# Two attention layers, a quantized gated feed-forward and routed experts

A Trainium2 kernel in raw Bass, and a series of changes to it. Each change is traced through the code, then its result is given.

The kernel runs attention layers over 16 key/value heads, a gated feed-forward and a mixture of experts, with the token state kept in `core.x`. In the attention loop each turn handles one key/value head and walks `n` row blocks, 32 when `nq` is 2 and 16 when it is 1. The tensor engine issues projections, scores, transposes, value matmuls and output projections; the vector engine reduces scores and adds results into `x`. The scalar engine takes exponentials and copies PSUM out, and Pool computes the low halves of the weights, projections and `V` that are split in two. Counted semaphores such as `scored`, `maxed`, `exped`, `turned`, `p_hi`, `p_lo`, `valued`, `o_copied`, `out_done` and `added` order the engines, and on Pool a `before` wait chains each operation to its predecessor.

## The inputs

The reference program's inputs, by name, type and shape:

~~~text
L0_attn_inputs: float32 [2, 1024, 128]
L0_attn_W_qkv: float32 [128, 4096]
L0_attn_W_out: float32 [2048, 128]
L0_ffn_w_gate: int32 [384, 128]
L0_ffn_w_up: int32 [384, 128]
L0_ffn_w_down: int32 [128, 384]
L1_attn_Wq: float32 [128, 1024]
L1_attn_Wk: float32 [128, 1024]
L1_attn_Wv: float32 [128, 1024]
L1_attn_Wo: float32 [1024, 128]
L1_attn_bo: float32 [128]
L1_ffn_gate_w: float32 [8, 128]
L1_ffn_w1: float32 [8, 128, 128]
L1_ffn_b1: float32 [8, 128]
L1_ffn_w2: float32 [8, 128, 128]
L1_ffn_b2: float32 [8, 128]
~~~

## The kernel

This version passes the check below. Parts that the changes do not touch are left out, as marked.

~~~python
import numpy as np
import concourse.bass as bass
from concourse import mybir
from contextlib import ExitStack
F32 = mybir.dt.float32
F32R = mybir.dt.float32r
I32 = mybir.dt.int32
ALU = mybir.AluOpType
ACT = mybir.ActivationFunctionType
AX = mybir.AxisListType
P = 128
C = 128
BATCH = 2
SEQ = 1024
TOK = BATCH * SEQ
NT = TOK // P
QT = SEQ // P
D = 64
KVH = 16
FH = 384
E = 8
CAP = int(1.25 * TOK / E)
EPS = 1e-5
MASKED = -1e34
LANES = 4
def alibi_slopes(n):
    base = 2.0 ** (-2.0 ** (-(np.log2(n) - 3)))
    return (base ** np.arange(1, n + 1, dtype=np.float32)).astype(np.float32)
class Core:
    def __init__(self, nc, ctx):
        self.nc = nc
        def sb(name, shape, dt=F32):
            return ctx.enter_context(nc.sbuf_tensor(name, shape, dt))
        def ps(name, cols):
            return ctx.enter_context(nc.psum_tensor(name, [P, cols], F32))
# ... lines 36 to 43 left out
def wait_apart(eng, sem, value, passed):
    wait(eng, sem, value)
    if not isinstance(value, int):
        eng.sem_inc(passed, 1)
def wait(eng, sem, value):
    if isinstance(value, int) and value <= 0:
        return
    eng.wait_ge(sem, value)
class Norm:
    def __init__(self, core, ctx, name, exact):
        nc = core.nc
        self.core, self.exact = core, exact
        def sb(n, shape, dt=F32):
            return ctx.enter_context(nc.sbuf_tensor(f"{name}_{n}", shape, dt))
        def sem(n):
            return ctx.enter_context(nc.semaphore(f"{name}_{n}"))
# ... lines 60 to 75 left out
    STEPS = NT // LANES
# ... lines 77 to 79 left out
        def then(ins):
            n[0] += 1
            ins.then_inc(self.dve_done, 1)
            dve.wait_ge(self.dve_done, n[0])
        def wide(ap):
            return ap.unsqueeze(2).broadcast_to([P, LANES, C])
# ... lines 86 to 110 left out
    def scalar(self, act, hi=None):
        nc = self.core.nc
        for g in range(self.STEPS):
            s = slice(g * LANES, (g + 1) * LANES)
            act.wait_ge(self.var_ready, g + 1)
            nc.scalar.activation(self.std[:, s], self.var[:, s], ACT.Sqrt).then_inc(self.std_ready, 1)
        for g in range(self.STEPS):
            act.wait_ge(self.turned, g + 1)
            out = self.xT if self.exact else hi
            nc.scalar.activation(out[:, g * 512:(g + 1) * 512], self.core.TP[g % 2][:], ACT.Copy)\
                .then_inc(self.rounded, 1)
    def tensor(self, pe):
        nc = self.core.nc
        for g in range(self.STEPS):
            pe.wait_ge(self.xn_ready, g + 1)
            if g >= 2:
                pe.wait_ge(self.rounded if self.exact else self.split, g - 1)
            for n in range(LANES):
                last = nc.tensor.transpose(self.core.TP[g % 2][:, n * P:(n + 1) * P],
                                           self.xn[:, g * LANES + n, :], self.core.ident[:])
            last.then_inc(self.turned, 1)
class Attention:
    def __init__(self, core, ctx, name, nq, w_q, w_k, w_out, slopes):
# ... lines 134 to 136 left out
        self.alibi = slopes is not None
        self.n = 2 * nq * QT
        self.groups = self.n // 4
        self.chunks = 12 * self.n // QT
        self.parts = 1 + nq
        self.proj = 2 * self.parts
        def sb(n, shape, dt=F32):
            return ctx.enter_context(nc.sbuf_tensor(f"{name}_{n}", shape, dt))
        def sem(n):
            return ctx.enter_context(nc.semaphore(f"{name}_{n}"))
        self.xh = sb("xh", [P, TOK], F32R)
        self.xl = sb("xl", [P, TOK], F32R)
        self.V = sb("V", [P, NT, KVH * D])
# ... lines 150 to 154 left out
    def loop_memory(self, ctx):
        nc, name, nq = self.core.nc, self.name, self.nq
        def sb(n, shape, dt=F32):
            return ctx.enter_context(nc.sbuf_tensor(f"{name}_{n}", shape, dt))
        def sem(n):
            return ctx.enter_context(nc.semaphore(f"{name}_{n}"))
# ... lines 161 to 200 left out
        self.added = sem("added")
    def place(self, s):
        s %= self.n
        return s // (self.nq * QT), (s // QT) % self.nq, s % QT
    def first_chunk(self, s):
        t = s % QT
        return (s // QT) * 12 + (t if t < 4 else 4 + 2 * (t - 4))
    def score_banks(self, s):
        first = self.first_chunk(s) % 4
        return self.core.scores[:, first * 512:first * 512 + (s % QT + 1) * P]
    def scores_free(self, s):
        users = [k for k in range(s - 4, s)
                 if {c % 4 for c in range(self.first_chunk(k), self.end_chunk(k))}
                 & {c % 4 for c in range(self.first_chunk(s), self.end_chunk(s))}]
        return max(users) + 1
    def end_chunk(self, s):
        return self.first_chunk(s) + (1 if s % QT < 4 else 2)
    def at(self, i, per_turn, count):
        return i * per_turn + count
    def projections(self, s, last):
        half = self.n // 2
        phase, k = s // half, s % half
        if s >= self.n or (phase == 1 and last):
            return None
        at = [0, 1, 5, 8, 9, 13] if self.nq == 2 else [0, 1, 3, 5]
        return (1 - phase, at.index(k)) if k in at else None
    def steps(self, first, last):
        for s in range(self.n + (5 if last else 0)):
            def live(k):
                return k < self.n and (k >= 0 or not first)
            yield s, live
    def part_of(self, b, m):
        part, cols = m // 2, slice((m % 2) * 512, (m % 2) * 512 + 512)
        return part, cols
    def sync(self, sp):
        w_q, w_k, w_out, nq = self.w_q, self.w_k, self.w_out, self.nq
        def load(j):
            if not isinstance(j, int) or j > 0:
                sp.wait_ge(self.w_lo, j)
            sp.dma_start(self.raw_qk[:, 0, :], w_k[:, bass.ds(j * D, D)]).then_inc(self.qk_loaded, 16)
            sp.dma_start(self.raw_qk[:, 1:1 + nq, :],
                         w_q[:, bass.ds(j * (nq * D), nq * D)].rearrange("c (h d) -> c h d", d=D))\
                .then_inc(self.qk_loaded, 16)
            if not isinstance(j, int) or j > 0:
                sp.wait_ge(self.w_o_ready, j)
            rows = w_out[bass.ds(j * (nq * D), nq * D), :].rearrange("(h d) c -> d h c", d=D)
            for half in range(2):
                sp.dma_start(self.raw_out[half * D:(half + 1) * D, :, :], rows)\
                    .then_inc(self.out_loaded, 16)
        load(0)
        with sp.Fori(1, KVH) as j:
            load(j)
    def gpsimd(self, pool):
        nc, n, nq = self.core.nc, self.n, self.nq
        PJ = 2 * self.proj
        def w_lo(j, before):
            wait(pool, *before)
            wait(pool, self.w_hi, j + 1)
            wait(pool, self.qk_loaded, (j + 1) * 32)
            for twice in range(2):
                last = nc.gpsimd.tensor_tensor(self.w_proj[:, :, 1, twice, :], self.raw_qk[:],
                                               self.w_proj[:, :, 0, twice, :].bitcast(F32), ALU.subtract)
            last.then_inc(self.w_lo, 1)
            return self.w_lo, j + 1
        def v_lo(j, b, count, before):
            wait(pool, *before)
            wait(pool, self.v_hi, count)
            nc.gpsimd.tensor_tensor(self.VS[b][:, :, 1, :], self.V[:, b * QT:(b + 1) * QT, bass.ds(j * D, D)],
                                    self.VS[b][:, :, 0, :].bitcast(F32), ALU.subtract).then_inc(self.v_lo, 1)
            return self.v_lo, count
        def w_o(j, freed, before):
            wait(pool, *before)
            wait(pool, self.out_loaded, (j + 1) * 32)
            wait_apart(pool, self.out_done, freed, self.pool_passed)
            nc.gpsimd.tensor_copy(self.w_o[:], self.raw_out[:]).then_inc(self.w_o_ready, 1)
            return self.w_o_ready, j + 1
        def bias(j, h, freed, count, before):
            wait(pool, *before)
            wait_apart(pool, self.maxed, freed, self.pool_passed)
            nc.gpsimd.tensor_copy(self.slope[:, h:h + 1], self.slopes[:, bass.ds(j * nq + h, 1)])\
                .then_inc(self.slope_ready, 1)
            wait_apart(pool, self.slope_ready, count, self.pool_passed)
            nc.gpsimd.tensor_scalar(self.bias[h][:], self.rel[:], self.slope[:, h:h + 1], None, ALU.mult)\
                .then_inc(self.bias_ready, 1)
            return self.bias_ready, count
        def project_lo(b, m, event, before):
            part, cols = self.part_of(b, m)
            wait(pool, *before)
            wait(pool, self.pj_hi, event + 1)
            if part == 0:
                hi, lo, rows = self.KH[b][:, cols], self.KL[b][:, cols], slice(0, P)
            else:
                hi = lo = self.Q[b][part - 1][D:P, cols]
                rows = slice(D, P)
            nc.gpsimd.tensor_tensor(lo, self.pj_copy[rows, :], hi.bitcast(F32), ALU.subtract)\
                .then_inc(self.pj_lo, 1)
            return self.pj_lo, event + 1
        def turn(i, last, before):
            for s in range(n):
                if pj := self.projections(s, last):
                    phase = s // (n // 2)
                    before = project_lo(*pj, self.at(i, PJ, self.proj * (1 + phase) + pj[1]), before)
                if s == 1 and nq == 2:
                    before = bias(i, 1, self.at(i, n, 0), self.at(i, nq, 2), before)
                if s == 4:
                    before = w_o(i, self.at(i, self.groups, 0), before)
                if s == 5:
                    before = v_lo(i, 1, self.at(i, 2, 2), before)
                if last:
                    continue
                if s == n // 2 - 1:
                    before = w_lo(i + 1, before)
                if s == n // 2 + 5:
                    before = v_lo(i + 1, 0, self.at(i, 2, 3), before)
                if self.alibi and s == n - 1:
                    before = bias(i + 1, 0, self.at(i, n, n - (nq - 1) * QT), self.at(i, nq, nq + 1), before)
        before = w_lo(0, (self.w_lo, 0))
        before = v_lo(0, 0, 1, before)
        if self.alibi:
            before = bias(0, 0, 0, 1, before)
        for m in range(self.proj):
            before = project_lo(0, m, m, before)
        turn(0, False, before)
        def end_of_turn(i):
            return (self.bias_ready, self.at(i, nq, 1)) if self.alibi else (self.v_lo, self.at(i, 2, 1))
        with pool.Fori(1, KVH - 1) as i:
            turn(i, False, end_of_turn(i))
        turn(KVH - 1, True, end_of_turn(KVH - 1))
    def scalar(self, act):
        nc, n, nq = self.core.nc, self.n, self.nq
        G, CH, PJ = self.groups, self.chunks, 2 * self.proj
        def w_hi(j, freed):
            wait(act, self.qk_loaded, (j + 1) * 32)
            wait(act, self.pj_done, freed)
            for twice in range(2):
                last = nc.scalar.activation(self.w_proj[:, :, 0, twice, :], self.raw_qk[:], ACT.Copy)
            last.then_inc(self.w_hi, 1)
        def v_hi(j, b, freed):
            wait(act, self.valued, freed)
            nc.scalar.activation(self.VS[b][:, :, 0, :], self.V[:, b * QT:(b + 1) * QT, bass.ds(j * D, D)],
                                 ACT.Copy).then_inc(self.v_hi, 1)
        def project_hi(b, m, event, freed):
            part, cols = self.part_of(b, m)
            wait(act, self.pj_done, event + 1)
            wait(act, self.scored, freed)
            out = self.KH[b] if part == 0 else self.Q[b][part - 1]
            nc.scalar.activation(out[:, cols], self.core.PJ[:], ACT.Copy)
            wait(act, self.pj_lo, event)
            rows = slice(0, P) if part == 0 else slice(D, P)
            nc.scalar.activation(self.pj_copy[rows, :], self.core.PJ[rows, :], ACT.Copy).then_inc(self.pj_hi, 1)
        def turn(i, first, last):
            for s, live in self.steps(first, last):
                e = s - 2
                if live(e):
                    b, h, t = self.place(e)
                    g = t // 4
                    for c in range(self.first_chunk(e), self.end_chunk(e)):
                        wait(act, self.turned, self.at(i, CH, c + 1))
                        if t % 4 == 0:
                            wait(act, self.valued, self.at(i, G, e // 4 - 1))
                        k0 = 4 * (c - self.first_chunk(e))
                        nk = min(4, t + 1 - k0)
                        nc.scalar.activation(self.PH[g][:, k0:k0 + nk, (t % 4) * P:(t % 4 + 1) * P],
                                             self.core.TP[c % 2][:, 0:nk * P].rearrange("p (k q) -> p k q", q=P),
                                             ACT.Copy).then_inc(self.p_hi, 1)
                if s < n:
                    b, h, t = self.place(s)
                    nk = (t + 1) * P
                    wait(act, self.maxed, self.at(i, n, s + 1))
                    nc.scalar.activation(self.prob[s % 4][:, 0:nk], self.prob[s % 4][:, 0:nk], ACT.Exp,
                                         bias=self.neg_max[:, s % 4:s % 4 + 1], scale=-1.0,
                                         accum_out=self.row_sum[:, s % 16:s % 16 + 1]).then_inc(self.exped, 1)
                if pj := self.projections(s, last):
                    phase = s // (n // 2)
                    project_hi(*pj, self.at(i, PJ, self.proj * (1 + phase) + pj[1]),
                               self.at(i, n, phase * (n // 2)))
                if (s - 4) % 4 == 3 and live(s - 4):
                    q = (s - 4) // 4
                    wait(act, self.valued, self.at(i, G, q + 1))
                    wait(act, self.out_done, self.at(i, G, q - 1))
                    nc.scalar.activation(self.o_sb[q % 2][:], self.core.O[:], ACT.Copy).then_inc(self.o_copied, 1)
                if s == 5:
                    v_hi(i, 1, self.at(i, G, 0))
                if s == n // 2 - 1 and not last:
                    w_hi(i + 1, self.at(i, PJ, 2 * self.proj))
                if s == n // 2 + 5 and not last:
                    v_hi(i + 1, 0, self.at(i, G, G // 2))
        w_hi(0, 0)
        v_hi(0, 0, 0)
        for m in range(self.proj):
            project_hi(0, m, m, 0)
        turn(0, True, False)
# ... lines 393 to 395 left out
    def vector(self, dve):
        nc, n, nq = self.core.nc, self.n, self.nq
        G, CH, PJ = self.groups, self.chunks, 2 * self.proj
        def turn(i, first, last):
            for s, live in self.steps(first, last):
                if s < n:
                    b, h, t = self.place(s)
                    nk = (t + 1) * P
                    if self.alibi and t == 0 and b == 0:
                        wait(dve, self.bias_ready, self.at(i, nq, h + 1))
                    wait(dve, self.turned, self.at(i, CH, self.end_chunk(s - 4)))
                    wait_apart(dve, self.scored, self.at(i, n, s + 1), self.passed)
                    nc.vector.tensor_tensor_reduce(
                        out=self.prob[s % 4][:, 0:nk], in0=self.score_banks(s),
                        in1=self.bias[h if self.alibi else 0][:, SEQ - nk:SEQ], scale=-1.0 / 8, scalar=3e38,
                        op0=ALU.add, op1=ALU.min, accum_out=self.neg_max[:, s % 4:s % 4 + 1]).then_inc(self.maxed, 1)
                e = s - 2
                if live(e):
                    b, h, t = self.place(e)
                    g = t // 4
                    for c in range(self.first_chunk(e), self.end_chunk(e)):
                        wait(dve, self.p_hi, self.at(i, CH, c + 1))
                        k0 = 4 * (c - self.first_chunk(e))
                        nk = min(4, t + 1 - k0)
                        cols = slice((t % 4) * P, (t % 4 + 1) * P)
                        nc.vector.tensor_tensor(self.PL[g][:, k0:k0 + nk, cols],
                                                self.core.TP[c % 2][:, 0:nk * P].rearrange("p (k q) -> p k q", q=P),
                                                self.PH[g][:, k0:k0 + nk, cols].bitcast(F32),
                                                ALU.subtract).then_inc(self.p_lo, 1)
                if (s - 5) % 4 == 3 and live(s - 5):
                    q = (s - 5) // 4
                    b, h, t = self.place(s - 5)
                    r = 4 * (q % 4)
                    wait(dve, self.exped, self.at(i, n, s - 4))
                    nc.vector.reciprocal(self.recip[:, r:r + 4], self.row_sum[:, r:r + 4]).then_inc(self.recip_done, 1)
                    wait(dve, self.recip_done, self.at(i, G, q + 1))
                    wait(dve, self.out_done, self.at(i, G, q + 1))
                    wait(dve, self.added, self.at(i, G, q))
                    for k in range(4):
                        x = self.core.x[:, b * QT + t - 3 + k, :]
                        last_add = nc.vector.scalar_tensor_tensor(
                            out=x, in0=self.core.O[:, k * C:(k + 1) * C], scalar=self.recip[:, r + k:r + k + 1],
                            in1=x, op0=ALU.mult, op1=ALU.add)
                    last_add.then_inc(self.added, 1)
        turn(0, True, False)
        with dve.Fori(1, KVH - 1) as i:
            turn(i, False, False)
        turn(KVH - 1, False, True)
    def tensor(self, pe):
        nc, n, nq = self.core.nc, self.n, self.nq
        G, CH, PJ = self.groups, self.chunks, 2 * self.proj
        def project(b, m, event, weights):
            part, cols = self.part_of(b, m)
            tok = slice(b * SEQ + cols.start, b * SEQ + cols.stop)
            if m == 0:
                wait(pe, self.w_lo, weights)
            wait(pe, self.pj_hi, event)
            w = [self.w_proj[:, part, k, :, :].rearrange("c a d -> c (a d)") for k in range(2)]
            nc.tensor.matmul(self.core.PJ[:], w[0], self.xh[:, tok], start=True, stop=False)
            nc.tensor.matmul(self.core.PJ[:], w[1], self.xh[:, tok], start=False, stop=False)
            nc.tensor.matmul(self.core.PJ[:], w[0], self.xl[:, tok], start=False, stop=True)\
                .then_inc(self.pj_done, 1)
        def turn(i, first, last):
            for s, live in self.steps(first, last):
                if s < n:
                    b, h, t = self.place(s)
                    if s % (n // 2) == 0:
                        wait(pe, self.pj_lo, self.at(i, PJ, self.proj * (1 + b)))
                    wait(pe, self.maxed, self.at(i, n, self.scores_free(s)))
                    q = self.Q[b][h][:, t * P:(t + 1) * P]
                    for k0 in range(0, (t + 1) * P, 512):
                        k1 = min(k0 + 512, (t + 1) * P)
                        out = self.score_banks(s)[:, k0:k1]
                        nc.tensor.matmul(out, q, self.KH[b][:, k0:k1], start=True, stop=False)
                        mm = nc.tensor.matmul(out, q, self.KL[b][:, k0:k1], start=False, stop=True)
                    mm.then_inc(self.scored, 1)
                if pj := self.projections(s, last):
                    phase = s // (n // 2)
                    project(*pj, self.at(i, PJ, self.proj * (1 + phase) + pj[1]), self.at(i, 1, 1 + phase))
                e = s - 2
                if live(e):
                    b, h, t = self.place(e)
                    wait(pe, self.exped, self.at(i, n, e + 1))
                    for c in range(self.first_chunk(e), self.end_chunk(e)):
                        wait(pe, self.p_lo, self.at(i, CH, c - 1))
                        k0 = 4 * (c - self.first_chunk(e))
                        for k in range(k0, min(k0 + 4, t + 1)):
                            mm = nc.tensor.transpose(self.core.TP[c % 2][:, (k - k0) * P:(k - k0 + 1) * P],
                                                     self.prob[e % 4][:, k * P:(k + 1) * P], self.core.ident[:])
                        mm.then_inc(self.turned, 1)
                for piece in range(2):
                    e = s - 3 - piece
                    if e % 4 != 3 or not live(e):
                        continue
                    b, h, t = self.place(e)
                    g, q = t // 4, e // 4
                    if piece == 0:
                        wait(pe, self.p_lo, self.at(i, CH, self.end_chunk(e)))
                        wait(pe, self.added, self.at(i, G, q))
                        if e % (n // 2) == 3:
                            wait(pe, self.v_lo, self.at(i, 2, 1 + b))
                    half = (t + 1) // 2
                    for k in range(piece * half, (piece + 1) * half):
                        lo = max(0, k - 4 * g) * P
                        v = self.VS[b][:, k, :, :].rearrange("k a d -> k (a d)")
                        nc.tensor.matmul(self.core.O[:, lo:512], v, self.PH[g][:, k, lo:512],
                                         start=(k == 0), stop=False)
                        mm = nc.tensor.matmul(self.core.O[:, lo:512], v, self.PL[g][:, k, lo:512],
                                              start=False, stop=(k == t))
                    if piece == 1:
                        mm.then_inc(self.valued, 1)
                e = s - 5
                if e % 4 == 3 and live(e):
                    b, h, t = self.place(e)
                    q = e // 4
                    wait(pe, self.o_copied, self.at(i, G, q + 1))
                    if e == 3:
                        wait(pe, self.w_o_ready, self.at(i, 1, 1))
                    for k in range(4):
                        mm = nc.tensor.matmul(self.core.O[:, k * C:(k + 1) * C],
                                              self.o_sb[q % 2][:, k * P:(k + 1) * P], self.w_o[:, h, :],
                                              start=True, stop=True)
                    mm.then_inc(self.out_done, 1)
        for m in range(self.proj):
            project(0, m, m, 1)
# ... lines 521 to 524 left out
def attention_layer(core, name, nq, w_q, w_k, w_v, w_out, slopes, x_in=None, bo=None):
    nc = core.nc
    with ExitStack() as ctx:
        att = Attention(core, ctx, name, nq, w_q, w_k, w_out, slopes)
        with ExitStack() as c1:
            norm = Norm(core, c1, name + "_norm", exact=False)
            wv = c1.enter_context(nc.sbuf_tensor(f"{name}_wv", [P, KVH * D], F32))
            wvh = c1.enter_context(nc.sbuf_tensor(f"{name}_wvh", [P, KVH * D], F32R))
            wvl = c1.enter_context(nc.sbuf_tensor(f"{name}_wvl", [P, KVH * D], F32R))
            bo_row = c1.enter_context(nc.sbuf_tensor(f"{name}_bo", [1, C], F32))
            def sem(n):
                return c1.enter_context(nc.semaphore(f"{name}_{n}"))
# ... lines 537 to 542 left out
            def _(sp):
                if x_in is not None:
                    for g in range(4):
                        sp.dma_start(core.x[:, 4 * g:4 * g + 4, :],
                                     x_in[4 * g * P:4 * (g + 1) * P, :].rearrange("(n p) c -> p n c", p=P))\
                            .then_inc(x_loaded, 16)
                sp.dma_start(wv[:], w_v).then_inc(wv_loaded, 16)
                if bo is not None:
                    sp.dma_start(bo_row[:], bo.rearrange("(a c) -> a c", a=1)).then_inc(bo_loaded, 16)
            @block.gpsimd
            def _(pool):
                if x_in is not None:
                    nc.gpsimd.memset(core.ident[:], 0.0).then_inc(const_step, 1)
                    nc.gpsimd.memset(core.ones_row[:], 1.0).then_inc(const_step, 1)
                    pool.wait_ge(const_step, 2)
                    nc.gpsimd.affine_select(out=core.ident[:], in_=core.ident[:], compare_op=ALU.not_equal,
                                            fill=1.0, base=0, pattern=[[-1, P]], channel_multiplier=1)\
                        .then_inc(const_ready, 1)
                table = att.rel if att.alibi else att.bias[0]
                if att.alibi:
                    for h in range(att.nq * KVH):
                        nc.gpsimd.memset(att.slopes[:, h:h + 1], float(slopes[h]))
                    nc.gpsimd.iota(table[:], pattern=[[8, SEQ]], base=-8 * (SEQ - P), channel_multiplier=-8,
                                   allow_small_or_imprecise_dtypes=True).then_inc(const_step, 1)
                else:
                    nc.gpsimd.memset(table[:], 0.0).then_inc(const_step, 1)
                pool.wait_ge(const_step, 3 if x_in is not None else 1)
                nc.gpsimd.affine_select(out=table[:], in_=table[:], compare_op=ALU.is_ge, fill=MASKED,
                                        base=SEQ - P, pattern=[[-1, SEQ]], channel_multiplier=1)
# ... lines 572 to 586 left out
            def _(act):
                norm.scalar(act, att.xh)
                act.wait_ge(wv_loaded, 16)
                nc.scalar.activation(wvh[:], wv[:], ACT.Copy).then_inc(wv_hi, 1)
                for t in range(NT):
                    act.wait_ge(v_done, t + 1)
                    nc.scalar.activation(att.V[:, t, 0:512], core.S[t % 2][:, 0:512], ACT.Copy).then_inc(v_act, 1)
            @block.tensor
            def _(pe):
# ... lines 596 to 604 left out
                for t in range(NT):
# ... lines 606 to 609 left out
                    for half in range(2):
# ... lines 611 to 614 left out
                        mm = nc.tensor.matmul(out, xl, wvh[:, cols], start=False, stop=True)
                    mm.then_inc(v_done, 1)
        with ExitStack() as c2:
            att.loop_memory(c2)
            block = c2.enter_context(nc.Block())
            @block.sync
            def _(sp):
                att.sync(sp)
            @block.gpsimd
            def _(pool):
                att.gpsimd(pool)
            @block.scalar
            def _(act):
                att.scalar(act)
            @block.vector
            def _(dve):
                att.vector(dve)
            @block.tensor
            def _(pe):
                att.tensor(pe)
def feed_forward(core, w_gate, w_up, w_down):
    nc = core.nc
    NF = FH // P
    SCALE = float(np.float32(1.0 / 127.0))
    with ExitStack() as ctx:
        norm = Norm(core, ctx, "ffn_norm", exact=True)
        def sb(n, shape, dt=F32):
            return ctx.enter_context(nc.sbuf_tensor(f"ffn_{n}", shape, dt))
        def sem(n):
            return ctx.enter_context(nc.semaphore(f"ffn_{n}"))
# ... lines 645 to 654 left out
        def _(sp):
            for k, w in enumerate((w_gate, w_up)):
                sp.dma_start(w_int[k][:], w.rearrange("(n f) c -> f n c", f=P)).then_inc(loaded, 16)
            sp.dma_start(w_int[2][:], w_down.rearrange("c (n f) -> c n f", f=P)).then_inc(loaded, 16)
        @block.gpsimd
        def _(pool):
            pool.wait_ge(loaded, 48)
            for k in range(3):
                nc.gpsimd.tensor_scalar(w_f[k][:], w_int[k][:], SCALE, None, ALU.mult).then_inc(dequant, 1)
        @block.tensor
        def _(pe):
            for k in range(3):
                pe.wait_ge(dequant, k + 1)
                for n in range(NF):
                    mm = nc.tensor.transpose(core.S[k % 2][:, (512 * (k // 2)) + n * P:(512 * (k // 2)) + (n + 1) * P],
                                             w_f[k][:, n, :], core.ident[:])
                mm.then_inc(turned, 1)
            norm.tensor(pe)
            pe.wait_ge(copied, 3)
            def down(c):
                pe.wait_ge(hidden, NF * (c + 1))
                if c >= 1:
                    pe.wait_ge(added, c)
                for k in range(4):
                    for f in range(NF):
                        mm = nc.tensor.matmul(core.O[:, k * C:(k + 1) * C], h[c % 2][:, f, k * P:(k + 1) * P],
                                              w_T[2][:, f, :], start=(f == 0), stop=(f == NF - 1))
                mm.then_inc(downed, 1)
            for c in range(4):
                pe.wait_ge(norm.rounded, c + 1)
# ... lines 685 to 698 left out
        def _(act):
            for k in range(3):
                act.wait_ge(turned, k + 1)
                o = 512 * (k // 2)
                nc.scalar.activation(w_T[k][:], core.S[k % 2][:, o:o + FH].rearrange("p (n c) -> p n c", c=P),
                                     ACT.Copy).then_inc(copied, 1)
            norm.scalar(act)
            for u in range(4 * NF):
                act.wait_ge(gated, u + 1)
                if u >= 2:
                    act.wait_ge(hidden, u - 1)
                nc.scalar.activation(silu[u % 2][:], core.S[u % 2][:, 0:512], ACT.Silu).then_inc(silued, 1)
        @block.vector
        def _(dve):
            norm.vector(dve)
            def add(c):
                dve.wait_ge(downed, c + 1)
                x = core.x[:, 4 * c:4 * c + 4, :]
                nc.vector.tensor_tensor(x, core.O[:].rearrange("p (n c) -> p n c", c=C), x, ALU.add)\
                    .then_inc(added, 1)
            for c in range(4):
                for f in range(NF):
# ... lines 721 to 730 left out
def mixture(core, gate_w, w1, b1, w2, b2):
    nc = core.nc
    with ExitStack() as ctx:
        norm = Norm(core, ctx, "moe_norm", exact=True)
        def sb(n, shape, dt=F32):
            return ctx.enter_context(nc.sbuf_tensor(f"moe_{n}", shape, dt))
        factor = sb("factor", [P, NT, E])
        any_kept = sb("any_kept", [1, 1], I32)
        with ExitStack() as c1:
            def sb1(n, shape, dt=F32):
                return c1.enter_context(nc.sbuf_tensor(f"gate_{n}", shape, dt))
            def sem(n):
                return c1.enter_context(nc.semaphore(f"gate_{n}"))
# ... lines 744 to 755 left out
            def _(sp):
                sp.dma_start(gw[:], gate_w).then_inc(loaded, 16)
            @block.gpsimd
            def _(pool):
                nc.gpsimd.memset(ones[:], 1.0).then_inc(consts, 1)
                nc.gpsimd.iota(order[:], pattern=[[-1, E]], base=E, channel_multiplier=0,
                               allow_small_or_imprecise_dtypes=True).then_inc(consts, 1)
            @block.tensor
            def _(pe):
                pe.wait_ge(loaded, 16)
                nc.tensor.transpose(core.PJ[:, 0:E], gw[:], core.ident[0:E, 0:E]).then_inc(gw_turned, 1)
                norm.tensor(pe)
                pe.wait_ge(gw_copied, 1)
                pe.wait_ge(norm.rounded, norm.STEPS)
                for t in range(NT):
                    mm = nc.tensor.matmul(core.PJ[:, t * E:(t + 1) * E], norm.xT[:, t * P:(t + 1) * P], gwT[:],
                                          start=True, stop=True)
                mm.then_inc(logits_done, 1)
                pe.wait_ge(consts, 2)
                pe.wait_ge(counted, 1)
                nc.tensor.matmul(core.O[:, 0:E], ones[:], count[:], start=True, stop=True).then_inc(summed, 1)
            @block.scalar
            def _(act):
                act.wait_ge(gw_turned, 1)
                nc.scalar.activation(gwT[:], core.PJ[:, 0:E], ACT.Copy).then_inc(gw_copied, 1)
                norm.scalar(act)
                act.wait_ge(shifted, 1)
                nc.scalar.activation(probs[:], left[:], ACT.Exp).then_inc(exped, 1)
            @block.vector
            def _(dve):
                norm.vector(dve)
                n = [0]
                def then(ins):
                    n[0] += 1
                    ins.then_inc(dve_done, 1)
                    dve.wait_ge(dve_done, n[0])
                def by_row(ap):
                    return ap.unsqueeze(2).broadcast_to([P, NT, E])
                def by_expert(ap):
                    return ap.unsqueeze(1).broadcast_to([P, NT, E])
# ... lines 796 to 798 left out
                nc.vector.tensor_tensor(left[:], logits, by_row(most[:]), ALU.subtract).then_inc(shifted, 1)
                dve.wait_ge(exped, 1)
                then(nc.vector.reduce_sum(total[:], probs[:], AX.X))
                then(nc.vector.reciprocal(total[:], total[:]))
                then(nc.vector.tensor_tensor(probs[:], probs[:], by_row(total[:]), ALU.mult))
                dve.wait_ge(consts, 2)
                def top(p, out):
                    then(nc.vector.reduce_max(most[:], p[:], AX.X))
                    then(nc.vector.tensor_tensor(score[:], p[:], by_row(most[:]), ALU.is_equal))
                    then(nc.vector.tensor_tensor(score[:], score[:], by_expert(order[:]), ALU.mult))
                    then(nc.vector.reduce_max(most[:], score[:], AX.X))
                    then(nc.vector.tensor_tensor(out[:], score[:], by_row(most[:]), ALU.is_equal))
# ... lines 811 to 814 left out
                then(nc.vector.tensor_tensor(first[:], first[:], second[:], ALU.add))
                nc.vector.reduce_sum(count[:], first[:].rearrange("p n e -> p e n"), AX.X).then_inc(counted, 1)
                then(nc.vector.tensor_tensor(probs[:], probs[:], first[:], ALU.mult))
                dve.wait_ge(summed, 1)
# ... lines 819 to 822 left out
def experts(core, xT, factor, any_kept, w1, b1, w2, b2):
    nc = core.nc
    CH = 4
    with ExitStack() as ctx:
        def sb(n, shape, dt=F32):
            return ctx.enter_context(nc.sbuf_tensor(f"exp_{n}", shape, dt))
        def sem(n):
            return ctx.enter_context(nc.semaphore(f"exp_{n}"))
# ... lines 831 to 839 left out
        def _(sp):
            kept = sp.value_load(any_kept[0:1, 0:1], min_val=0, max_val=1)
            with sp.If(kept > 0):
                def load(e):
                    wait(sp, downed, e * CH)
                    one = bass.ds(e, 1)
                    sp.dma_start(w[0][:], w1[one, :, :].rearrange("e f c -> (e f) c")).then_inc(loaded, 16)
                    sp.dma_start(w[1][:], w2[one, :, :].rearrange("e g f -> (e g) f")).then_inc(loaded, 16)
                    sp.dma_start(b1_col[:], b1[one, :].rearrange("e f -> f e")).then_inc(loaded, 16)
                    sp.dma_start(b2_row[:], b2[one, :]).then_inc(loaded, 16)
# ... lines 850 to 853 left out
        def _(pe):
            kept = pe.value_load(any_kept[0:1, 0:1], min_val=0, max_val=1)
            with pe.If(kept > 0):
                def expert(e):
                    wait(pe, loaded, (e + 1) * 64)
                    for k in range(2):
                        mm = nc.tensor.transpose(core.TP[k][:, 0:P], w[k][:], core.ident[:])
                    mm.then_inc(turned, 1)
                    wait(pe, copied, e + 1)
                    def down(c):
                        wait(pe, silued, e * CH + (c + 1))
                        wait(pe, added, e * CH + (c - 1))
                        for k in range(4):
                            out = out_bank[c % 2][:, k * P:(k + 1) * P]
                            nc.tensor.matmul(out, h[c % 2][:, k * P:(k + 1) * P], wT[1][:], start=True, stop=False)
                            mm = nc.tensor.matmul(out, core.ones_row[:], b2_row[:], start=False, stop=True)
                        mm.then_inc(downed, 1)
                    for c in range(CH):
                        wait(pe, silued, e * CH + (c - 1))
                        nc.tensor.matmul(core.S[c % 2][:, 0:512], wT[0][:], xT[:, c * 512:(c + 1) * 512],
                                         start=True, stop=True).then_inc(upped, 1)
                        if c >= 1:
                            down(c - 1)
# ... lines 877 to 881 left out
        def _(act):
            kept = act.value_load(any_kept[0:1, 0:1], min_val=0, max_val=1)
            with act.If(kept > 0):
                def expert(e):
                    wait(act, turned, e + 1)
                    wait(act, downed, e * CH)
                    for k in range(2):
                        last = nc.scalar.activation(wT[k][:], core.TP[k][:, 0:P], ACT.Copy)
                    last.then_inc(copied, 1)
                    for c in range(CH):
                        wait(act, upped, e * CH + (c + 1))
                        wait(act, downed, e * CH + (c - 1))
                        nc.scalar.activation(h[c % 2][:], core.S[c % 2][:, 0:512], ACT.Silu, bias=b1_col[:, 0:1])\
                            .then_inc(silued, 1)
# ... lines 896 to 902 left out
                def expert(e):
                    for c in range(CH):
                        wait(dve, downed, e * CH + (c + 1))
                        wait(dve, added, e * CH + c)
                        for k in range(4):
                            t = 4 * c + k
                            last = nc.vector.scalar_tensor_tensor(
                                out=core.x[:, t, :], in0=out_bank[c % 2][:, k * P:(k + 1) * P],
                                scalar=factor[:, t, bass.ds(e, 1)], in1=core.x[:, t, :], op0=ALU.mult, op1=ALU.add)
                        last.then_inc(added, 1)
# ... lines 913 to 915 left out
def store(core, out):
    nc = core.nc
    with nc.semaphore("stored") as stored, nc.Block() as block:
        @block.sync
        def _(sp):
            sp.dma_start(out.rearrange("(n p) c -> p n c", p=P), core.x[:]).then_inc(stored, 16)
            sp.wait_ge(stored, 16)
# ... lines 923 to 936 left out
_INS = ['L0_attn_inputs', 'L0_attn_W_qkv', 'L0_attn_W_out', 'L0_ffn_w_gate', 'L0_ffn_w_up', 'L0_ffn_w_down',
        'L1_attn_Wq', 'L1_attn_Wk', 'L1_attn_Wv', 'L1_attn_Wo', 'L1_attn_bo',
        'L1_ffn_gate_w', 'L1_ffn_w1', 'L1_ffn_b1', 'L1_ffn_w2', 'L1_ffn_b2']
def kernel(**inputs):
# ... lines 941 to 945 left out
    for name in _INS:
        a = np.ascontiguousarray(inputs[name])
        arrays[name] = a
        aps[name] = nc.dram_tensor(name, a.shape, mybir.dt.from_np(a.dtype), kind="ExternalInput").ap()
    out = nc.dram_tensor("out", (BATCH, SEQ, C), F32, kind="ExternalOutput").ap()
# ... lines 951 to 954 left out
~~~

## The check

Each version is built for the chip and then run in the instruction-level simulator with its race detector on. The run must end, and the outputs must be finite and agree with the reference within bounds. A version can fail by a data race (a PSUM bank conflict among them), a semaphore race, a deadlock, NaN or inf, wrong values, a read of memory that it has not written, or a refusal by the build. The simulator fills memory that was never written with NaN and refuses most reads of bytes that still belong to an earlier tile.

## Change 1, to the kernel above

~~~diff
--- before.py
+++ after.py
@@ -253,39 +253,32 @@
     def gpsimd(self, pool):
         nc, n, nq = self.core.nc, self.n, self.nq
         PJ = 2 * self.proj
-        def w_lo(j, before):
-            wait(pool, *before)
+        def w_lo(j):
             wait(pool, self.w_hi, j + 1)
             wait(pool, self.qk_loaded, (j + 1) * 32)
             for twice in range(2):
                 last = nc.gpsimd.tensor_tensor(self.w_proj[:, :, 1, twice, :], self.raw_qk[:],
                                                self.w_proj[:, :, 0, twice, :].bitcast(F32), ALU.subtract)
             last.then_inc(self.w_lo, 1)
-            return self.w_lo, j + 1
-        def v_lo(j, b, count, before):
-            wait(pool, *before)
+        def v_lo(j, b, count):
             wait(pool, self.v_hi, count)
             nc.gpsimd.tensor_tensor(self.VS[b][:, :, 1, :], self.V[:, b * QT:(b + 1) * QT, bass.ds(j * D, D)],
                                     self.VS[b][:, :, 0, :].bitcast(F32), ALU.subtract).then_inc(self.v_lo, 1)
-            return self.v_lo, count
-        def w_o(j, freed, before):
-            wait(pool, *before)
+        def w_o(j, freed):
             wait(pool, self.out_loaded, (j + 1) * 32)
             wait_apart(pool, self.out_done, freed, self.pool_passed)
             nc.gpsimd.tensor_copy(self.w_o[:], self.raw_out[:]).then_inc(self.w_o_ready, 1)
-            return self.w_o_ready, j + 1
-        def bias(j, h, freed, count, before):
-            wait(pool, *before)
+        def bias(j, h, freed, count):
+            if not self.alibi:
+                return
             wait_apart(pool, self.maxed, freed, self.pool_passed)
             nc.gpsimd.tensor_copy(self.slope[:, h:h + 1], self.slopes[:, bass.ds(j * nq + h, 1)])\
                 .then_inc(self.slope_ready, 1)
             wait_apart(pool, self.slope_ready, count, self.pool_passed)
             nc.gpsimd.tensor_scalar(self.bias[h][:], self.rel[:], self.slope[:, h:h + 1], None, ALU.mult)\
                 .then_inc(self.bias_ready, 1)
-            return self.bias_ready, count
-        def project_lo(b, m, event, before):
+        def project_lo(b, m, event):
             part, cols = self.part_of(b, m)
-            wait(pool, *before)
             wait(pool, self.pj_hi, event + 1)
             if part == 0:
                 hi, lo, rows = self.KH[b][:, cols], self.KL[b][:, cols], slice(0, P)
@@ -294,38 +287,34 @@
                 rows = slice(D, P)
             nc.gpsimd.tensor_tensor(lo, self.pj_copy[rows, :], hi.bitcast(F32), ALU.subtract)\
                 .then_inc(self.pj_lo, 1)
-            return self.pj_lo, event + 1
-        def turn(i, last, before):
+        def turn(i, last):
             for s in range(n):
                 if pj := self.projections(s, last):
                     phase = s // (n // 2)
-                    before = project_lo(*pj, self.at(i, PJ, self.proj * (1 + phase) + pj[1]), before)
+                    project_lo(*pj, self.at(i, PJ, self.proj * (1 + phase) + pj[1]))
                 if s == 1 and nq == 2:
-                    before = bias(i, 1, self.at(i, n, 0), self.at(i, nq, 2), before)
+                    bias(i, 1, self.at(i, n, 0), self.at(i, nq, 2))
                 if s == 4:
-                    before = w_o(i, self.at(i, self.groups, 0), before)
+                    w_o(i, self.at(i, self.groups, 0))
                 if s == 5:
-                    before = v_lo(i, 1, self.at(i, 2, 2), before)
+                    v_lo(i, 1, self.at(i, 2, 2))
                 if last:
                     continue
                 if s == n // 2 - 1:
-                    before = w_lo(i + 1, before)
+                    w_lo(i + 1)
                 if s == n // 2 + 5:
-                    before = v_lo(i + 1, 0, self.at(i, 2, 3), before)
-                if self.alibi and s == n - 1:
-                    before = bias(i + 1, 0, self.at(i, n, n - (nq - 1) * QT), self.at(i, nq, nq + 1), before)
-        before = w_lo(0, (self.w_lo, 0))
-        before = v_lo(0, 0, 1, before)
-        if self.alibi:
-            before = bias(0, 0, 0, 1, before)
+                    v_lo(i + 1, 0, self.at(i, 2, 3))
+                if s == n - (nq - 1) * QT + 1 or (nq == 1 and s == n - 1):
+                    bias(i + 1, 0, self.at(i, n, n - (nq - 1) * QT), self.at(i, nq, nq + 1))
+        w_lo(0)
+        v_lo(0, 0, 1)
+        bias(0, 0, 0, 1)
         for m in range(self.proj):
-            before = project_lo(0, m, m, before)
-        turn(0, False, before)
-        def end_of_turn(i):
-            return (self.bias_ready, self.at(i, nq, 1)) if self.alibi else (self.v_lo, self.at(i, 2, 1))
+            project_lo(0, m, m)
+        turn(0, False)
         with pool.Fori(1, KVH - 1) as i:
-            turn(i, False, end_of_turn(i))
-        turn(KVH - 1, True, end_of_turn(KVH - 1))
+            turn(i, False)
+        turn(KVH - 1, True)
     def scalar(self, act):
         nc, n, nq = self.core.nc, self.n, self.nq
         G, CH, PJ = self.groups, self.chunks, 2 * self.proj
~~~

The change removes the `before` waits that chained each Pool operation to its predecessor, and issues `bias(i + 1, 0, ...)` earlier in the turn when `nq` is 2. Two things are to be checked: whether Pool instructions that touch the same bytes are still ordered by some semaphore wait, and whether `bias[0]` is rewritten only after its last reader in the turn, with `bias_ready` counts still matching.

With `nq` = 2, Pool runs `w_o` at step 4 of turn 0 and `project_lo` of event 8 at step 5. That `project_lo` has one wait, `wait(pool, self.pj_hi, event + 1)`. The scalar engine raises `pj_hi` to 9 after `wait(act, self.pj_lo, event)`, which covers Pool only up to `project_lo` of step 1. Nothing on the way waits for `w_o_ready`; the tensor engine first does so at `e == 3`, step 8.

The two share no byte, yet `w_o` reads `raw_out` on 128 partitions and `project_lo` reads `pj_copy` from `slice(D, P)`, partitions 64 to 127. The Trainium skill, GPSIMD Engine Reference, says that a Q7 core starts its next instruction once its own share is done. The copy begins at partition 0 and `project_lo` at 64, so the same sixteen partitions can fall to different cores in the two instructions, and one core can read them while another still reads them for the copy; the race detector counts that as a race.

`bias[0]` serves rows 0-7 and 16-23, and its rewrite waits for `maxed` at 24, with `bias_ready` counted in unchanged order. That place holds; the clash at step 5 is unordered.

Verdict: it fails with a data race.

Result: the version failed with a data race.

~~~text
RaceCondition: Serialization hazard (Pool instruction with Q7 core 4 reading SBUF partitions 64-79 then Pool instruction with Q7 core 0 reading SBUF partitions 64-79): the earlier instruction is Pool instruction #58 and engine Pool is only synchronized with Pool instructions through #56 when the current instruction issues; two Q7 cores both reading, or both writing, the same 16 SBUF partitions at the same time can corrupt data and hang the Pool engine (seen on trn2 hardware). Make the Pool engine wait for the earlier instruction's completion before it issues the current one.
Earlier instruction:
I-523 :  PL TensorCopy wait:S[a0_out_loaded]>=32 out=[dt.float32@a0_w_o_set:[[256, 128], [1, 256]]] in=[dt.float32@a0_raw_out_set:[[256, 128], [1, 256]]]  update:S[a0_w_o_ready]++1
Current instruction:
[cut]
~~~

## Change 2, to the kernel above

~~~diff
--- before.py
+++ after.py
@@ -19,6 +19,7 @@
 KVH = 16
 FH = 384
 E = 8
+LAG = 3
 CAP = int(1.25 * TOK / E)
 EPS = 1e-5
 MASKED = -1e34
@@ -140,6 +141,7 @@
         self.chunks = 12 * self.n // QT
         self.parts = 1 + nq
         self.proj = 2 * self.parts
+        self.weights_step = self.n // 2 - 2
         def sb(n, shape, dt=F32):
             return ctx.enter_context(nc.sbuf_tensor(f"{name}_{n}", shape, dt))
         def sem(n):
@@ -222,10 +224,10 @@
         phase, k = s // half, s % half
         if s >= self.n or (phase == 1 and last):
             return None
-        at = [0, 1, 5, 8, 9, 13] if self.nq == 2 else [0, 1, 3, 5]
+        at = {2: ([0, 2, 6, 8, 10, 13], [2, 4, 6, 8, 10, 13]), 1: ([0, 2, 3, 5], [1, 2, 4, 6])}[self.nq][phase]
         return (1 - phase, at.index(k)) if k in at else None
     def steps(self, first, last):
-        for s in range(self.n + (5 if last else 0)):
+        for s in range(self.n + (LAG + 3 if last else 0)):
             def live(k):
                 return k < self.n and (k >= 0 or not first)
             yield s, live
@@ -302,15 +304,15 @@
                     before = project_lo(*pj, self.at(i, PJ, self.proj * (1 + phase) + pj[1]), before)
                 if s == 1 and nq == 2:
                     before = bias(i, 1, self.at(i, n, 0), self.at(i, nq, 2), before)
-                if s == 4:
+                if s == 5:
                     before = w_o(i, self.at(i, self.groups, 0), before)
-                if s == 5:
+                if s == 6:
                     before = v_lo(i, 1, self.at(i, 2, 2), before)
                 if last:
                     continue
-                if s == n // 2 - 1:
+                if s == self.weights_step:
                     before = w_lo(i + 1, before)
-                if s == n // 2 + 5:
+                if s == n // 2 + 6:
                     before = v_lo(i + 1, 0, self.at(i, 2, 3), before)
                 if self.alibi and s == n - 1:
                     before = bias(i + 1, 0, self.at(i, n, n - (nq - 1) * QT), self.at(i, nq, nq + 1), before)
@@ -350,7 +352,7 @@
             nc.scalar.activation(self.pj_copy[rows, :], self.core.PJ[rows, :], ACT.Copy).then_inc(self.pj_hi, 1)
         def turn(i, first, last):
             for s, live in self.steps(first, last):
-                e = s - 2
+                e = s - LAG
                 if live(e):
                     b, h, t = self.place(e)
                     g = t // 4
@@ -374,8 +376,8 @@
                     phase = s // (n // 2)
                     project_hi(*pj, self.at(i, PJ, self.proj * (1 + phase) + pj[1]),
                                self.at(i, n, phase * (n // 2)))
-                if (s - 4) % 4 == 3 and live(s - 4):
-                    q = (s - 4) // 4
+                if (s - LAG - 2) % 4 == 3 and live(s - LAG - 2):
+                    q = (s - LAG - 2) // 4
                     wait(act, self.valued, self.at(i, G, q + 1))
                     wait(act, self.out_done, self.at(i, G, q - 1))
                     nc.scalar.activation(self.o_sb[q % 2][:], self.core.O[:], ACT.Copy).then_inc(self.o_copied, 1)
@@ -409,7 +411,7 @@
                         out=self.prob[s % 4][:, 0:nk], in0=self.score_banks(s),
                         in1=self.bias[h if self.alibi else 0][:, SEQ - nk:SEQ], scale=-1.0 / 8, scalar=3e38,
                         op0=ALU.add, op1=ALU.min, accum_out=self.neg_max[:, s % 4:s % 4 + 1]).then_inc(self.maxed, 1)
-                e = s - 2
+                e = s - LAG
                 if live(e):
                     b, h, t = self.place(e)
                     g = t // 4
@@ -422,11 +424,12 @@
                                                 self.core.TP[c % 2][:, 0:nk * P].rearrange("p (k q) -> p k q", q=P),
                                                 self.PH[g][:, k0:k0 + nk, cols].bitcast(F32),
                                                 ALU.subtract).then_inc(self.p_lo, 1)
-                if (s - 5) % 4 == 3 and live(s - 5):
-                    q = (s - 5) // 4
-                    b, h, t = self.place(s - 5)
+                e = s - LAG - 3
+                if e % 4 == 3 and live(e):
+                    q = e // 4
+                    b, h, t = self.place(e)
                     r = 4 * (q % 4)
-                    wait(dve, self.exped, self.at(i, n, s - 4))
+                    wait(dve, self.exped, self.at(i, n, e + 1))
                     nc.vector.reciprocal(self.recip[:, r:r + 4], self.row_sum[:, r:r + 4]).then_inc(self.recip_done, 1)
                     wait(dve, self.recip_done, self.at(i, G, q + 1))
                     wait(dve, self.out_done, self.at(i, G, q + 1))
@@ -472,7 +475,7 @@
                 if pj := self.projections(s, last):
                     phase = s // (n // 2)
                     project(*pj, self.at(i, PJ, self.proj * (1 + phase) + pj[1]), self.at(i, 1, 1 + phase))
-                e = s - 2
+                e = s - LAG
                 if live(e):
                     b, h, t = self.place(e)
                     wait(pe, self.exped, self.at(i, n, e + 1))
@@ -484,7 +487,7 @@
                                                      self.prob[e % 4][:, k * P:(k + 1) * P], self.core.ident[:])
                         mm.then_inc(self.turned, 1)
                 for piece in range(2):
-                    e = s - 3 - piece
+                    e = s - LAG - 1 - piece
                     if e % 4 != 3 or not live(e):
                         continue
                     b, h, t = self.place(e)
@@ -504,7 +507,7 @@
                                               start=False, stop=(k == t))
                     if piece == 1:
                         mm.then_inc(self.valued, 1)
-                e = s - 5
+                e = s - LAG - 3
                 if e % 4 == 3 and live(e):
                     b, h, t = self.place(e)
                     q = e // 4
~~~

The change adds `LAG = 3`, shifts the probability, value and output stages one step later, respaces the projections, and moves Pool's `w_o`, `v_lo` and `w_lo` but not the scalar engine's `v_hi` and `w_hi`. Two things are to be checked: whether `prob[s % 4]` is transposed before its reuse four steps later, and whether Pool's waits on `w_hi` and `v_hi` close no cycle.

Row `e` is transposed in tensor step `e + 3`. The vector engine writes `prob[s % 4]` after waiting for `turned` at `self.at(i, CH, self.end_chunk(s - 4))`, so row `s - 4` must be transposed, which is tensor step `s - 1`. Those transposes need `exped` of row `s - 4` and `p_lo` no further than row `s - 5`, a product of vector step `s - 2`. The scores ahead of them need `maxed` of at most `s - 1`. The reuse is held back by work that never needs it.

Pool runs `w_lo` at step 14 or 6 (`nq` 2 or 1), and the scalar engine runs `w_hi` at 15 or 7. The scalar engine waits on Pool directly only through `wait(act, self.pj_lo, event)`. The first half's projections end at step 13 or 5 on both engines and the next comes at 18 or 9, so the scalar engine reaches `w_hi` while Pool is parked. Its `v_hi` calls stand at 5 and `n // 2 + 5`, one step before Pool's `v_lo`, and wait for `valued` from tensor steps 4 and `n // 2 + 4`. No circle closes.

Verdict: it passes the check.

Result: the version passed the check.

## Change 3, on top of change 2

~~~diff
--- before.py
+++ after.py
@@ -381,11 +381,11 @@
                     wait(act, self.valued, self.at(i, G, q + 1))
                     wait(act, self.out_done, self.at(i, G, q - 1))
                     nc.scalar.activation(self.o_sb[q % 2][:], self.core.O[:], ACT.Copy).then_inc(self.o_copied, 1)
-                if s == 5:
+                if s == 6:
                     v_hi(i, 1, self.at(i, G, 0))
-                if s == n // 2 - 1 and not last:
+                if s == self.weights_step and not last:
                     w_hi(i + 1, self.at(i, PJ, 2 * self.proj))
-                if s == n // 2 + 5 and not last:
+                if s == n // 2 + 6 and not last:
                     v_hi(i + 1, 0, self.at(i, G, G // 2))
         w_hi(0, 0)
         v_hi(0, 0, 0)
~~~

The change moves the scalar engine's `v_hi` and `w_hi` calls to the steps at which Pool runs `v_lo` and `w_lo`. Two things are to be checked: whether `w_hi` at `weights_step` finds every projection counted in its `pj_done` wait already issuable, and whether scalar and Pool agree on the order of these calls for both values of `nq`, so that neither waits on the other in a circle.

`w_hi(i + 1, self.at(i, PJ, 2 * self.proj))` waits for `pj_done` at 12i + 12 when `nq` is 2 and 8i + 8 when it is 1. The last projection in that count has event 12i + 11 or 8i + 7, issued by the tensor engine in step 13 or 5. The scalar engine's own `project_hi` of that step runs `wait(act, self.pj_done, event + 1)`, the same count. `weights_step` is 14 or 6, one step on, so the wait is already met there.

For `nq` = 2 both engines handle projections at 0, 2, 6, then v at 6, projections at 8, 10, 13, w at 14, projections at 18, 20, 22, v at 22, then 24, 26, 29. For `nq` = 1 the order is 0, 2, 3, 5, then v and w at 6, then 9, 10, 12, 14, and v at 14. Within a step both run projection, v, w.

The scalar engine waits on Pool directly only for `pj_lo` of the preceding projection, and `v_hi` waits for `valued` from tensor steps 4 and `n // 2 + 4`. Each Pool wait on `pj_hi`, `v_hi` or `w_hi` therefore names scalar work that needs only earlier Pool work.

Verdict: it passes the check.

Result: the version passed the check.

## Change 4, on top of change 2

~~~diff
--- before.py
+++ after.py
@@ -475,7 +475,7 @@
                 if pj := self.projections(s, last):
                     phase = s // (n // 2)
                     project(*pj, self.at(i, PJ, self.proj * (1 + phase) + pj[1]), self.at(i, 1, 1 + phase))
-                e = s - LAG
+                e = s - 2
                 if live(e):
                     b, h, t = self.place(e)
                     wait(pe, self.exped, self.at(i, n, e + 1))
@@ -487,7 +487,7 @@
                                                      self.prob[e % 4][:, k * P:(k + 1) * P], self.core.ident[:])
                         mm.then_inc(self.turned, 1)
                 for piece in range(2):
-                    e = s - LAG - 1 - piece
+                    e = s - 3 - piece
                     if e % 4 != 3 or not live(e):
                         continue
                     b, h, t = self.place(e)
@@ -507,7 +507,7 @@
                                               start=False, stop=(k == t))
                     if piece == 1:
                         mm.then_inc(self.valued, 1)
-                e = s - LAG - 3
+                e = s - 5
                 if e % 4 == 3 and live(e):
                     b, h, t = self.place(e)
                     q = e // 4
~~~

The change returns the tensor engine's transposes, value matmuls and output projection to offsets 2, 3 and 5, while the scalar and vector engines keep `LAG`. Two things are to be checked: whether the tensor engine's waits on `p_lo` and `o_copied` are met by work that needs only what it has already issued, and whether `O` passes between its writers and readers under `valued`, `o_copied`, `out_done` and `added`.

Chunks of row `s - 2` run `wait(pe, self.p_lo, self.at(i, CH, c - 1))`, which reaches no further than row `s - 3`. Vector step `s` subtracts row `s - 3` behind a reduction needing `scored` at `s + 1`, and the tensor engine issues those scores before its transposes. The scalar copy of row `s - 3` needs transposes of tensor step `s - 1`. The value block for `e = s - 3` waits on the same row. The output block for `e = s - 5` waits for `o_copied` from scalar step `s`; ahead of that copy stand the exponential of row `s` and any `project_hi`, fed by scores and a projection already issued. Neither wait reaches forward.

For a group ending at row `e`, `O` is filled in tensor steps `e + 3` and `e + 4`, copied after `valued`, rewritten in step `e + 5` after `o_copied`, and read in vector step `e + 6` after `out_done`. The next group's first matmul, in tensor step `e + 7`, waits for `added`. Every handover of `O` has its own counted wait.

Verdict: it passes the check.

Result: the version passed the check.
